# A change to a kernel

A Trainium2 kernel in raw Bass. Each change is traced through the code before it is run; then its result is given, and at the end why.

## The inputs

From the reference program:

~~~python
kernel_name = 'mk_seq_postln_d1_jaxref_r8_41e9c8'
~~~

The reference program's inputs, by name, type and shape:

~~~text
L0_attn_x: float32 [1, 2048, 128]
L0_attn_Wq: float32 [128, 128]
L0_attn_Wk: float32 [128, 128]
L0_attn_Wv: float32 [128, 128]
L0_ffn_wqkv: float32 [2, 128, 1536]
L0_ffn_q_scale: float32 [2, 64]
L0_ffn_k_scale: float32 [2, 64]
L0_ffn_wo: float32 [2, 512, 128]
L0_ffn_ln_g: float32 [2, 128]
L0_ffn_ln_b: float32 [2, 128]
L0_ffn_w1: float32 [2, 128, 682]
L0_ffn_b1: float32 [2, 682]
L0_ffn_w2: float32 [2, 341, 128]
L0_ffn_b2: float32 [2, 128]
~~~

## The kernel

This version passes the check below. Parts that the changes do not touch are left out, as marked.

~~~python
import concourse.bass as bass
from concourse import mybir
from contextlib import ExitStack
import numpy as np
P = 128
N = 2048
TILES = N // P
D = 128
DEPTH = 2
HEADS = 8
DH = 64
PAIRS = HEADS // 2
# ... lines 13 to 16 left out
GROUP = 512
GROUPS = N // GROUP
NEG = -3.0e38
EPS = 1e-5
HALVES = ((0, 64), (64, 128))
def build(nc, x, w_qkv1, rope1, w_qkv, q_scale, k_scale, w_o, ln_g, ln_b, w_1, b_1, w_2, b_2, xpos, out):
# ... lines 23 to 26 left out
    AX = mybir.AxisListType
    ctx = ExitStack()
    with ctx:
        def sb(name, shape, dt=F):
            return ctx.enter_context(nc.sbuf_tensor(name, shape, dt))
        def sem(name):
            return ctx.enter_context(nc.semaphore(name))
        ident = sb("ident", [P, P])
# ... lines 35 to 53 left out
        x_tok = flat[:, 0:N].rearrange("p (t d) -> p t d", d=D)
        w1st = flat[:, N:N + 5 * P].rearrange("p (a e) -> p a e", a=5)
        qk_all = sb("qk_all", [P, TILES, 2 * HEADS, DH])
        arena = qk_all[:].rearrange("p t h d -> p (t h d)")
        rope = arena[:, 0:2 * N].rearrange("p (a n) -> p a n", a=2)
        xt, qt, kt = (arena[:, N * a:N * (a + 1)] for a in (2, 3, 4))
        v1 = arena[:, 5 * N:6 * N].rearrange("p (t d) -> p t d", d=D)
        vx = arena[0:1, 6 * N:7 * N].rearrange("p (t d) -> p t d", d=D)
        rope_tmp = arena[:, 7 * N:7 * N + 2 * GROUP].rearrange("p (a n) -> p a n", a=2)
# ... lines 63 to 67 left out
        bias = sb("bias", [P, 2])
# ... lines 69 to 77 left out
        pbuf = big[:, 0:2 * N].rearrange("p (u n) -> p u n", u=2)
        ptb = big[:, 2 * N:2 * N + 1024].rearrange("p (b n) -> p b n", b=2)
        ptx = big[:, 2 * N + 1024:2 * N + 1152]
        sq = big[:, 0:2048].rearrange("p (u n) -> p u n", u=2)
        qn, ts, tc = (big[:, 1024 * a:1024 * (a + 1)].rearrange("p (h d) -> p h d", d=DH) for a in (0, 1, 2))
        qr, sc, pt2 = (big[:, 1024 * a:1024 * (a + 1)] for a in (2, 3, 4))
# ... lines 84 to 88 left out
        ot = sb("ot", [P, PAIRS, P])
        smax = sb("smax", [P, 8])
        ssum = sb("ssum", [P, 8])
# ... lines 92 to 94 left out
        rs = qk_all[:, 2:4, :, :].rearrange("p t h d -> p (t h d)")
        hn = qk_all[:, 4:6, :, :].rearrange("p t h d -> p (t h d)")
        sqf = qk_all[:, 6:8, :, :].rearrange("p t h d -> p (t h d)")
        ge = qk_all[:, 8:10, :, :].rearrange("p t h d -> p (t h d)")
        gu = qk_all[:, 10:12, :, :].rearrange("p t h d -> p (t h d)")
# ... lines 100 to 114 stand in the diff
        s_hs, s_proj, s_sq, s_qs, s_vsv, s_ks, s_ss = [sem(n) for n in (
            "hs_staged", "qkv_in_psum", "squared", "q_saved", "v_saved", "k_saved", "sumsq_made")]
# ... lines 117 to 124 stand in the diff
        s_vst = [sem("v_staged_0"), sem("v_staged_1")]
        s_cp, s_hc, s_sqf, s_vp2, s_ln, s_rs, s_hr, s_hn = [sem(n) for n in (
            "centred_in_psum", "centred_saved", "centred_squared", "var_in_psum", "var_log", "rstd_row", "hn_scaled", "hn_made")]
        s_g, s_a, s_ge, s_gu, s_y2, s_xf = [sem(n) for n in (
            "gate_in_psum", "value_in_psum", "gelu_made", "gated", "ffn_y", "ffn_out")]
        s_fs, s_ft, s_fo, s_out = sem("final_sum"), sem("final_in_psum"), sem("final_normed"), sem("out_written")
        def after(eng, semaphore, value):
            if not isinstance(value, int) or value > 0:
                eng.wait_ge(semaphore, value)
        def tiles_in_pairs(eng, first, loop_from, loop_to, last, step):
            for t in range(first, loop_from):
                step(t, t % 2)
            with eng.Fori(loop_from // 2, loop_to // 2) as pair:
                for u in range(2):
                    step(2 * pair + u, u)
            for t in range(loop_to, last):
                step(t, t % 2)
        def staged(l, t, u):
            layer = 16 * (3 * TILES // 2 - (1 - u))
# ... lines 144 to 158 stand in the diff
            for s, v in enumerate((q_scale, k_scale)):
                for l in range(DEPTH):
                    sp.dma_start(qkscale[:, l, s, :], v[l:l + 1, :].to_broadcast([P, DH])).then_inc(s_tab, 16)
            for l in range(DEPTH):
                sp.dma_start(wo[:, l], w_o[l].rearrange("(g p) n -> p g n", p=P)).then_inc(s_wrest, 16)
                sp.dma_start(w1[:, l], w_1[l]).then_inc(s_wrest, 16)
                for j, (c, m) in enumerate(CHUNKS):
                    sp.dma_start(w2[0:m, l, j, :], w_2[l, c:c + m, :]).then_inc(s_wrest, 16)
                    for ag in range(2):
                        sp.dma_start(b1[0:m, l, ag, j:j + 1],
# ... lines 169 to 176 stand in the diff
                    sp.dma_start(v_dram[bass.ds(t, 1)].rearrange("o p n -> p (o n)"), v_tmp[:, u, :]).then_inc(s_vout[u], 16)
                tiles_in_pairs(sp, 0, 2, TILES, TILES, write_v)
                for u in range(2):
                    sp.wait_ge(s_vout[u], 8 * TILES * (l + 1))
                def stage(t, u):
                    T = TILES * l + t
                    after(sp, s_pv, T - 1)
                    sp.dma_start(vs[:, u, :], v_dram[bass.ds(t, 1)].rearrange("o p n -> p (o n)")).then_inc(s_vst[u], 16)
                    sp.dma_start(vm[0:64, u, :], v_dram[bass.ds(t, 1), 0:64].rearrange("o p n -> p (o n)")).then_inc(s_vst[u], 16)
                    if not (isinstance(t, int) and t == 0):
                        sp.dma_start(vm[64:128, u, :], v_dram[bass.ds(t - 1, 1), 64:128].rearrange("o p n -> p (o n)")).then_inc(s_vst[u], 16)
                tiles_in_pairs(sp, 0, 2, TILES, TILES, stage)
            for j in range(GROUPS):
                sp.wait_ge(s_fo, 4 * (j + 1))
                sp.dma_start(out.rearrange("b (t p) d -> p (b t) d", p=P)[:, 4 * j:4 * j + 4, :],
                             y_out[:, 4 * j:4 * j + 4, :]).then_inc(s_out, 16)
            sp.wait_ge(s_out, 16 * GROUPS)
        @block.gpsimd
        def _(pool):
            g = nc.gpsimd
            steps = [0]
            def chain(ins):
                steps[0] += 1
                ins.then_inc(s_cchain, 1)
                pool.wait_ge(s_cchain, steps[0])
            chain(g.memset(ident[:], 0.0))
            chain(g.affine_select(out=ident[:], in_=ident[:], compare_op=ALU.not_equal, fill=1.0, base=0,
                                  pattern=[[-1, P]], channel_multiplier=1))
            chain(g.tensor_copy(ident_bf[:], ident[:]))
# ... lines 206 to 209 left out
            chain(g.tensor_scalar(centre[:], ident[:], -1.0 / D, None, ALU.add))
            for m in (mask2, mask2_first):
                chain(g.memset(m[:], 0.0))
                for a, b in HALVES:
# ... lines 214 to 226 left out
            for l in range(DEPTH):
                if l == 0:
                    pool.wait_ge(s_tab, 16 * 8)
                src = xa if l else x0
                if l:
                    pool.wait_ge(s_xf, 2 * GROUPS * l)
                else:
                    pool.wait_ge(s_x0, 2 * GROUPS)
                def stage_h(t, u):
                    T = TILES * l + t
                    after(pool, s_proj, 3 * (T - 1))
# ... lines 238 to 242 left out
                    for h in range(2):
                        o, i = slice(32 * h, 32 * h + 32), slice(32 * (1 - h), 32 * (1 - h) + 32)
# ... lines 245 to 247 left out
                tiles_in_pairs(pool, 0, 2, TILES, TILES, stage_h)
                pool.wait_ge(s_scaled, 3 * TILES * (l + 1))
                def front(t, T):
                    pool.wait_ge(s_qn, T + 1)
                    after(pool, s_tt, 2 * T)
                    g.tensor_tensor(tc.rearrange("p (s h) d -> p s h d", s=2), qn.rearrange("p (s h) d -> p s h d", s=2),
                                    scaled[:, 0, :, bass.ds(t, 1), :].to_broadcast([P, 2, HEADS, DH]),
                                    ALU.mult).then_inc(s_tc, 1)
                def step(t, u):
                    T = TILES * l + t
                    if not (isinstance(t, int) and t + 1 >= TILES):
                        front(t + 1, T + 1)
                    if not (isinstance(t, int) and t < 0):
                        pool.wait_ge(s_inv, T + 1)
                        after(pool, s_pt, 2 * (T - 1))
                        g.tensor_tensor(pr[:, u, :].rearrange("p (b k) -> p b k", b=8), sc.rearrange("p (b k) -> p b k", b=8),
                                        sinv[:, :, None].to_broadcast([P, 8, P]), ALU.mult).then_inc(s_pn, 1)
                tiles_in_pairs(pool, -1, 2, TILES - 2, TILES, step)
        @block.tensor
# ... lines 267 to 298 stand in the diff
                for c in range(0, n, 512):
                    m = min(512, n - c)
                    mm(ps[:, c // 512, 0:m], qt[:, P * i:P * (i + 1)], kt[:, c:c + m], start=True,
                       stop=c // 512 not in masked, skip_group_check=True)
                ins = mm(ps[:, d // 512, d % 512:d % 512 + P], ident_bf[:], mask1[:, 0:P], start=False, stop=True, skip_group_check=True)
# ... lines 304 to 349 stand in the diff
                pe.wait_ge(s_ln1, t + 1)
                ins = tr(ps[:, t // 4, P * (t % 4):P * (t % 4 + 1)], x_tok[:, t, :], ident[:])
                if t % 4 == 3:
                    ins.then_inc(s_x0p, 1)
            for l in range(DEPTH):
                pe.wait_ge(s_wqkv, 16)
                if l == 0:
                    pe.wait_ge(s_x0, 2 * GROUPS)
                def project(t, u):
                    T = TILES * l + t
                    pe.wait_ge(s_hs, T + 1)
                    after(pe, s_vsv, T - 1)
                    after(pe, s_ks, T - 1)
                    for a in range(3):
                        mm(ps[:, 3 * u + a, :], hs[:, u, :], wqkv[:, l, INNER * a:INNER * (a + 1)], start=True, stop=True).then_inc(s_proj, 1)
                tiles_in_pairs(pe, 0, 2, TILES, TILES, project)
# ... lines 366 to 372 stand in the diff
                        for g in range(PAIRS):
# ... lines 374 to 380 stand in the diff
                           start=True, stop=False, skip_group_check=True)
                    pe.wait_ge(s_kev, T + 1)
                    pe.wait_ge(s_qev, T + 1)
                    even = kring[:, :, 0:4:3, :] if u == 0 else kring[:, :, 1:3, :]
                    odd = kring[:, :, u:u + 3:2, :]
                    for g in range(PAIRS):
                        for w, keys in enumerate((even, odd)):
                            c = 256 * (g % 2) + P * w
                            ins = mm(ps[:, 2 + g // 2, c:c + P], qbd[:, g, w].rearrange("p h q -> p (h q)"), keys[:, g],
                                     start=False, stop=True, skip_group_check=True)
                    ins.then_inc(s_s, 1)
                def outputs(t, T, u):
                    pe.wait_ge(s_pn, T + 1)
                    after(pe, s_xb, 2 * T)
                    for b in range(2):
                        for a in range(4):
                            c = 512 * b + P * a
                            ins = tr(ps[:, 4 + b, P * a:P * (a + 1)], pr[:, u, c:c + P], ident[:])
                        ins.then_inc(s_pt, 1)
                    pe.wait_ge(s_vst[u], staged(l, t, u))
                    after(pe, s_oe, 2 * T)
                    for b in range(2):
                        pe.wait_ge(s_pte, 2 * T + b + 1)
                        for a in range(4):
                            g, w = 2 * b + a // 2, a % 2
                            c = 512 * b + P * a
# ... lines 407 to 423 stand in the diff
                        pe.wait_ge(s_xb, 2 * (TILES * l + 4 * j + 4))
                        if j >= 2:
                            pe.wait_ge(s_sqf, J - 1)
                            pe.wait_ge(s_hc, J - 1)
                        mm(ps[:, j % 2, :], centre[:], xb[:, GROUP * j:GROUP * (j + 1)], start=True, stop=True).then_inc(s_cp, 1)
                    if j:
                        J = GROUPS * l + j - 1
                        pe.wait_ge(s_sqf, J + 1)
                        mm(ps[:, 2 + j - 1, :], average[:], sqf[:, GROUP * (j - 1):GROUP * j], start=True, stop=True).then_inc(s_vp2, 1)
                pe.wait_ge(s_ln, l + 1)
                for j in range(GROUPS):
                    J = GROUPS * l + j
                    pe.wait_ge(s_hn, J + 1)
                    for c, (o, m) in enumerate(CHUNKS):
                        after(pe, s_gu, 3 * (J - 1) + c + 1)
                        mm(ps[0:m, 2 * c, :], w1[:, l, HID + o:HID + o + m], hn[:, GROUP * j:GROUP * (j + 1)],
                           start=True, stop=True).then_inc(s_g, 1)
                        mm(ps[0:m, 2 * c + 1, :], w1[:, l, o:o + m], hn[:, GROUP * j:GROUP * (j + 1)],
                           start=True, stop=True).then_inc(s_a, 1)
                    after(pe, s_xf, 2 * J)
                    for c, (o, m) in enumerate(CHUNKS):
                        pe.wait_ge(s_gu, 3 * J + c + 1)
                        ins = mm(ps[:, 6, :], w2[0:m, l, c, :], gu[0:m, GROUP * c:GROUP * (c + 1)],
                                 start=c == 0, stop=c == len(CHUNKS) - 1)
                    ins.then_inc(s_y2, 1)
            for t in range(TILES):
                pe.wait_ge(s_fs, 2 * (t // 4 + 1))
                ins = tr(ps[:, t // 4, P * (t % 4):P * (t % 4 + 1)], fin[:, P * t:P * (t + 1)], ident[:])
                if t % 4 == 3:
                    ins.then_inc(s_ft, 1)
        @block.scalar
        def _(act):
            act_fn = nc.scalar.activation
# ... lines 457 to 480 stand in the diff
                        act.wait_ge(s_t1, ends1[i - 2])
# ... lines 482 to 489 stand in the diff
                act.wait_ge(s_x0p, j + 1)
                act_fn(x0[0:64, GROUP * j:GROUP * (j + 1)], ps[0:64, j, :], ACT.Copy).then_inc(s_x0, 1)
            for l in range(DEPTH):
                def project(t, u):
                    T = TILES * l + t
                    qk = qk_all[:, bass.ds(t, 1), :, :].rearrange("p o h d -> p (o h d)")
                    act.wait_ge(s_proj, 3 * T + 1)
                    after(act, s_ss, T - 1)
                    act_fn(sq[:, u, 0:INNER], ps[:, 3 * u, :], ACT.Square).then_inc(s_sq, 1)
                    act_fn(qk[:, 0:INNER], ps[:, 3 * u, :], ACT.Copy).then_inc(s_qs, 1)
                    act.wait_ge(s_proj, 3 * T + 3)
                    after(act, s_vout[u], 8 * (T - u))
                    act_fn(v_tmp[:, u, :], ps[:, 3 * u + 2, :],
                           ACT.Copy).then_inc(s_vsv, 1)
                    act.wait_ge(s_ks, T + 1)
                    act_fn(sq[:, u, INNER:2 * INNER], qk[:, INNER:2 * INNER], ACT.Square).then_inc(s_sq, 1)
                tiles_in_pairs(act, 0, 2, TILES, TILES, project)
                act.wait_ge(s_nm, l + 1)
                act_fn(ssm[:], ssm[:], ACT.Sqrt).then_inc(s_nq, 1)
                def transposed(t, T, u):
                    act.wait_ge(s_tt, 2 * T + 1)
                    act_fn(kring[:, :, u:u + 3:2, :], ps[:, 0, :].rearrange("p (g a k) -> p g a k", g=PAIRS, a=2),
                           ACT.Copy).then_inc(s_kev, 1)
                    act.wait_ge(s_tt, 2 * T + 2)
                    for h, (a, b) in enumerate(HALVES):
                        ins = act_fn(qbd[a:b, :, :, h, :], ps[a:b, 1, :].rearrange("p (g w q) -> p g w q", g=PAIRS, w=2), ACT.Copy)
# ... lines 516 to 540 stand in the diff
                    J = GROUPS * l + j
                    act.wait_ge(s_cp, J + 1)
                    act_fn(hc[:, GROUP * j:GROUP * (j + 1)], ps[:, j % 2, :], ACT.Copy).then_inc(s_hc, 1)
                    act_fn(sqf[:, GROUP * j:GROUP * (j + 1)], ps[:, j % 2, :], ACT.Square).then_inc(s_sqf, 1)
                act.wait_ge(s_vp2, GROUPS * (l + 1))
                act_fn(rs, ps[:, 2:6, :].rearrange("p b n -> p (b n)"), ACT.Ln, bias=eps[:, 0:1]).then_inc(s_ln, 1)
                act.wait_ge(s_ln, l + 1)
                act_fn(rs, rs, ACT.Exp, scale=-0.5).then_inc(s_rs, 1)
                for j in range(GROUPS):
                    J = GROUPS * l + j
                    for c, (o, m) in enumerate(CHUNKS):
                        act.wait_ge(s_g, 3 * J + c + 1)
                        after(act, s_gu, 3 * (J - 1) + c + 1)
                        act_fn(ge[0:m, GROUP * c:GROUP * (c + 1)], ps[0:m, 2 * c, :], ACT.Gelu,
                               bias=b1[0:m, l, 1, c:c + 1]).then_inc(s_ge, 1)
            act.wait_ge(s_ve, 2)
            act_fn(std[:], std[:], ACT.Sqrt).then_inc(s_sd, 1)
        @block.vector
# ... lines 559 to 573 stand in the diff
                    v.tensor_tensor(dst[:, part], rope_tmp[:, 0, :], rope_tmp[:, 1, :], ALU.add).then_inc(s_qkt, 1)
            def maximum1(i):
                dve.wait_ge(s_s1, i + 1)
                after(dve, s_e1, i - 1)
                v.tensor_reduce(nmax[:, i % 2:i % 2 + 1], ps[:, 0:4, :].rearrange("p b n -> p (b n)")[:, 0:keys1(i)],
                                AX.X, ALU.max, negate=True).then_inc(s_m1, 1)
                dve.wait_ge(s_m1, i + 1)
                v.tensor_scalar(bias[:, i % 2:i % 2 + 1], nmax[:, i % 2:i % 2 + 1], SCALE1, None, ALU.mult).then_inc(s_b1, 1)
            def residual1(i):
                v.reciprocal(rinv[:, i % 2:i % 2 + 1], rsum[:, i % 2:i % 2 + 1]).then_inc(s_ri1, 1)
                dve.wait_ge(s_ri1, i + 1)
                dve.wait_ge(s_pv1, ends1[i])
                v.scalar_tensor_tensor(x_tok[:, i, :], ps[:, 6 + i % 2, 0:P], rinv[:, i % 2:i % 2 + 1], x_tok[:, i, :],
                                       ALU.mult, ALU.add).then_inc(s_o1, 1)
                dve.wait_ge(s_o1, i + 1)
                v.bn_stats(stats[:, i, :], x_tok[:, i, :]).then_inc(s_bs, 1)
                dve.wait_ge(s_bs, i + 1)
                v.bn_aggr(mean_var[:, i, :], stats[:, i, :]).then_inc(s_ba, 1)
            def inverse_std(n):
                dve.wait_ge(s_ba, TILES * n)
                v.tensor_scalar(std[:], mean_var[:, :, 1], EPS, None, ALU.add).then_inc(s_ve, 1)
# ... lines 595 to 604 stand in the diff
            for t in range(TILES):
                v.tensor_scalar(x_tok[:, t, :], x_tok[:, t, :], mean_var[:, t, 0:1], rstd[:, t:t + 1],
                                ALU.subtract, ALU.mult).then_inc(s_ln1, 1)
            for j in range(GROUPS):
                dve.wait_ge(s_x0p, j + 1)
                v.tensor_copy(x0[64:128, GROUP * j + 1:GROUP * (j + 1) + 1], ps[64:128, j, :]).then_inc(s_x0, 1)
            for l in range(DEPTH):
                src = xa if l else x0
                def project(t, u):
# ... lines 614 to 618 left out
                    v.tensor_reduce(ss[:, bass.ds(t, 1), :].rearrange("p o h -> p (o h)"), sq[:, u, :].rearrange("p (h d) -> p h d", d=DH),
                                    AX.X, ALU.add).then_inc(s_ss, 1)
                tiles_in_pairs(dve, 0, 2, TILES, TILES, project)
# ... lines 622 to 629 left out
                def front(t, T):
                    after(dve, s_tc, T)
                    after(dve, s_ts, 2 * T)
                    v.tensor_tensor(qn, qk_all[:, bass.ds(t, 1), :, :].rearrange("p o h d -> p (o h) d"),
                                    rn[:, bass.ds(t, 1), :].rearrange("p o h -> p (o h)")[:, :, None].to_broadcast([P, 2 * HEADS, DH]),
                                    ALU.mult).then_inc(s_qn, 1)
                    dve.wait_ge(s_qn, T + 1)
                    after(dve, s_qr, T)
                    qh, th = (z.rearrange("p (s h) d -> p s h d", s=2) for z in (qn, ts))
                    for h in range(2):
                        o, i = slice(32 * h, 32 * h + 32), slice(32 * (1 - h), 32 * (1 - h) + 32)
                        v.tensor_tensor(th[:, :, :, o], qh[:, :, :, i],
                                        scaled[:, 1, :, bass.ds(t, 1), o].to_broadcast([P, 2, HEADS, 32]),
                                        ALU.mult).then_inc(s_ts, 1)
                def rotate(t, T):
# ... lines 645 to 665 stand in the diff
                        c = bass.ds(P * t + h, P)
# ... lines 667 to 685 stand in the diff
                    J = GROUPS * l + j
                    part = slice(GROUP * j, GROUP * (j + 1))
                    dve.wait_ge(s_hc, J + 1)
                    v.tensor_tensor(hn[:, part], hc[:, part], rs[:, part], ALU.mult).then_inc(s_hr, 1)
                    dve.wait_ge(s_hr, J + 1)
                    v.tensor_scalar(hn[:, part], hn[:, part], cols[:, l, 0:1], cols[:, l, 1:2], ALU.mult, ALU.add).then_inc(s_hn, 1)
                for j in range(GROUPS):
                    J = GROUPS * l + j
                    for c, (o, m) in enumerate(CHUNKS):
                        dve.wait_ge(s_a, 3 * J + c + 1)
                        dve.wait_ge(s_ge, 3 * J + c + 1)
                        after(dve, s_y2, J)
                        v.scalar_tensor_tensor(gu[0:m, GROUP * c:GROUP * (c + 1)], ps[0:m, 2 * c + 1, :], b1[0:m, l, 0, c:c + 1],
                                               ge[0:m, GROUP * c:GROUP * (c + 1)], ALU.add, ALU.mult).then_inc(s_gu, 1)
                    dve.wait_ge(s_y2, J + 1)
                    for h, (a, b) in enumerate(HALVES):
                        part = slice(GROUP * j + h, GROUP * (j + 1) + h)
                        v.scalar_tensor_tensor(xa[a:b, part], ps[a:b, 6, :], cols[a:b, l, 2:3], xb[a:b, part],
                                               ALU.add, ALU.add).then_inc(s_xf, 1)
                    if l == DEPTH - 1:
                        dve.wait_ge(s_xf, 2 * J + 2)
                        for h, (a, b) in enumerate(HALVES):
                            part = slice(GROUP * j + h, GROUP * (j + 1) + h)
                            v.tensor_tensor(fin[a:b, GROUP * j:GROUP * (j + 1)], xa[a:b, part], x0[a:b, part],
                                            ALU.add).then_inc(s_fs, 1)
# ... lines 711 to 717 left out
            for t in range(TILES):
                v.tensor_scalar(y_out[:, t, :], tile(t), mean_var[:, t, 0:1], rstd[:, t:t + 1],
                                ALU.subtract, ALU.mult).then_inc(s_fo, 1)
def rope_constants():
    i = np.arange(D // 2, dtype=np.float32)
    theta = np.power(np.float32(10000.0), (np.float32(-2.0) * i / np.float32(D)).astype(np.float32)).astype(np.float32)
    angle = np.arange(N, dtype=np.float32)[:, None] * theta[None, :]
    cos, sin = np.cos(angle).astype(np.float32), np.sin(angle).astype(np.float32)
    sign = np.where(np.arange(D) % 2 == 0, -1.0, 1.0).astype(np.float32)
    return np.ascontiguousarray(np.stack([np.repeat(cos, 2, 1).T, (np.repeat(sin, 2, 1) * sign).T]))
def xpos_constants():
    f = np.float32
    half = np.arange(0, DH, 2, dtype=f)
    inv = (f(1.0) / np.power(f(10000.0), half / f(DH))).astype(f)
    t = np.arange(N, dtype=f)
# ... lines 733 to 735 left out
    scale = np.power(base[None, :], power[:, None]).astype(f)
    both = lambda a: np.concatenate([a, a], -1).astype(f)
    cos, sin, scale = both(np.cos(freqs)), both(np.sin(freqs)), both(scale)
    sign = np.where(np.arange(DH) < DH // 2, -1.0, 1.0).astype(f)
    return np.ascontiguousarray(np.stack([cos * scale * f(8), sin * scale * sign * f(8), cos / scale, sin / scale * sign]))
def kernel(L0_attn_x, L0_attn_Wq, L0_attn_Wk, L0_attn_Wv, L0_ffn_wqkv, L0_ffn_q_scale, L0_ffn_k_scale, L0_ffn_wo,
# ... lines 742 to 756 left out
    for name, a in arrays.items():
        a = np.ascontiguousarray(np.asarray(a))
        feeds[f"in_{name}"] = a
        args.append(nc.dram_tensor(f"in_{name}", a.shape, mybir.dt.from_np(a.dtype), kind="ExternalInput").ap())
# ... lines 761 to 764 left out
~~~

## The check

Each version is built for the chip and then run in the instruction-level simulator with its race detector on. The run must end, and the outputs must be finite and agree with the reference within bounds. A version can fail by a data race, a semaphore race, a deadlock, NaN or inf, wrong values, a read of memory that it has not written, or a refusal by the build. The simulator fills memory that was never written with NaN and refuses most reads of bytes that still belong to an earlier tile. The race detector takes semaphore waits and drains, with what follows from them, as order. Queue order serves between TensorE's matmuls and transposes, except in the row-tile case below; on another engine it does not order a compute instruction's write after an earlier compute instruction's read, whatever the distance. It also counts as data races, when nothing orders them, two engines on one PSUM bank and 32-partition quadrant, reads included; two matmuls from different row tiles of one tiling mode into one bank and quadrant; and two Pool instructions in which different Q7 cores both read or both write the same 16 partitions, the cores being counted from each operand's start partition. A wait on an engine's compute instruction covers its earlier compute instructions. Most reads of SBUF or PSUM bytes last written under another tensor's name are refused, padding included.

## Change 1, to the kernel above

~~~diff
--- before.py
+++ after.py
@@ -100,15 +100,16 @@
         fin = qk_all[:, 12:14, :, :].rearrange("p t h d -> p (t h d)")
         y_out = qk_all[:, 14:16, :, :].rearrange("p t h d -> p (t h d)").rearrange("p (t d) -> p t d", d=D)
         ps = ctx.enter_context(nc.psum_tensor("ps", [P, 8, 512], F))
-        s_x, s_w1st, s_rope, s_wqkv, s_wrest, s_tab = [sem(n) for n in (
-            "x_loaded", "w1st_loaded", "rope_loaded", "wqkv_loaded", "wrest_loaded", "tables_loaded")]
+        s_x, s_rope = [[sem(f"{n}_loaded_{j}") for j in range(GROUPS)] for n in ("x", "rope")]
+        s_w1st, s_wqkv, s_wrest, s_tab = [sem(n) for n in ("w1st_loaded", "wqkv_loaded", "wrest_loaded", "tables_loaded")]
         s_const, s_cchain, s_scaled = sem("constants_made"), sem("constants_step"), sem("tables_scaled")
         s_xtp, s_xt = sem("xt_in_psum"), sem("xt_saved")
         s_qkp, s_rc, s_rsn, s_qkt = sem("qk_in_psum"), sem("rope_cos"), sem("rope_sin"), sem("qk_roped")
         s_vp, s_v = sem("v1_in_psum"), sem("v1_saved")
-        s_vx = sem("v1_rows_moved")
+        s_vx = [sem(f"v1_rows_moved_{j}") for j in range(GROUPS)]
         s_s1, s_m1, s_b1, s_e1 = sem("scores1"), sem("max1"), sem("bias1"), sem("exp1")
-        s_t1, s_te1, s_pv1, s_ri1, s_o1 = sem("p1_transposed"), sem("pt1_saved"), sem("out1"), sem("rinv1"), sem("res1")
+        s_t1, s_pv1, s_ri1, s_o1 = sem("p1_transposed"), sem("out1"), sem("rinv1"), sem("res1")
+        s_te1 = {"scalar": sem("pt1_saved_by_scalar"), "vector": sem("pt1_saved_by_vector")}
         s_bs, s_ba, s_sd, s_rd, s_ln1 = sem("bn_stats"), sem("bn_aggr"), sem("std_made"), sem("rstd_made"), sem("normed")
         s_ve, s_eps = sem("var_eps"), sem("eps_made")
         s_x0p, s_x0, s_xac = sem("x0_in_psum"), sem("x0_saved"), sem("xa_copied")
@@ -117,8 +118,8 @@
         s_nm, s_nq, s_nr = sem("norm_clipped"), sem("norm_rooted"), sem("norm_inverted")
         s_qn, s_tc, s_ts, s_qr = sem("qk_normed"), sem("times_cos"), sem("times_sin"), sem("qk_rotated")
         s_tt, s_kev, s_qev = sem("qk_transposed"), sem("kt_saved"), sem("qt_saved")
-        s_s, s_mx, s_sub, s_exp, s_sum, s_inv, s_pn = [sem(n) for n in (
-            "scores", "score_max", "score_shifted", "score_exp", "exp_sum", "exp_inv", "probs")]
+        s_s, s_mx, s_exp, s_inv, s_pn = [sem(n) for n in (
+            "scores", "score_max", "score_exp", "exp_inv", "probs")]
         s_pt, s_pte, s_pv, s_oe, s_y, s_xb = [sem(n) for n in (
             "probs_transposed", "pt_saved", "pv_in_psum", "ot_saved", "attn_y", "xb_made")]
         s_vout = [sem("v_written_0"), sem("v_written_1")]
@@ -144,15 +145,44 @@
             return layer * l + 24 * (t - u) + (48 if u else 32)
         def keys1(i):
             return min(P * (i + 1) + 1, N)
-        ends1 = list(np.cumsum([len(range(0, i + 1, 4)) + (keys1(i) > P * (i + 1)) for i in range(TILES)]).tolist())
+        LOTS = []
+        ends1 = []
+        by = {"scalar": 0, "vector": 0}
+        for i in range(TILES):
+            lots = [list(range(k, min(k + 4, i + 1))) for k in range(0, i + 1, 4)]
+            lots += [None] * (keys1(i) > P * (i + 1))
+            for n, keys in enumerate(lots):
+                who = "scalar" if n < 2 else "vector"
+                by[who] += 1
+                LOTS.append((i, keys, who, by[who]))
+            ends1.append(len(LOTS))
+        def lots_of(i):
+            return range(ends1[i - 1] if i else 0, ends1[i])
+        def await_saved1(eng, lot):
+            if lot >= 0:
+                _, _, who, count = LOTS[lot]
+                eng.wait_ge(s_te1[who], count)
+        def save1(eng, copy, lot):
+            _, keys, who, _ = LOTS[lot]
+            eng.wait_ge(s_t1, lot + 1)
+            after(eng, s_pv1, lot - 1)
+            if keys is None:
+                ins = copy(ptx[0:1, :], ps[0:1, 4 + lot % 2, 0:P])
+            else:
+                m = P * len(keys)
+                ins = copy(ptb[:, lot % 2, 0:m], ps[:, 4 + lot % 2, 0:m])
+            ins.then_inc(s_te1[who], 1)
         SCALE1 = 1.0 / float(np.sqrt(np.float32(D)))
         block = ctx.enter_context(nc.Block())
         @block.sync
         def _(sp):
-            sp.dma_start(x_tok[:], x.rearrange("b (t p) d -> p (b t) d", p=P)).then_inc(s_x, 16)
-            sp.dma_start(w1st[:], w_qkv1.rearrange("a p e -> p a e")).then_inc(s_w1st, 16)
-            for c in range(2):
-                sp.dma_start(rope[:, c, :], rope1[c]).then_inc(s_rope, 16)
+            for j in range(GROUPS):
+                sp.dma_start(x_tok[:, 4 * j:4 * j + 4, :], x.rearrange("b (t p) d -> p (b t) d", p=P)[:, 4 * j:4 * j + 4, :]).then_inc(s_x[j], 16)
+                if j == 0:
+                    sp.dma_start(w1st[:], w_qkv1.rearrange("a p e -> p a e")).then_inc(s_w1st, 16)
+            for j in range(GROUPS):
+                part = slice(GROUP * j, GROUP * (j + 1))
+                sp.dma_start(rope[:, :, part], rope1.rearrange("a p n -> p a n")[:, :, part]).then_inc(s_rope[j], 16)
             sp.dma_start(wqkv[:], w_qkv.rearrange("l p n -> p l n")).then_inc(s_wqkv, 16)
             for s in range(4):
                 sp.dma_start(table[:, s, :, :], xpos[s].rearrange("(t p) d -> p t d", p=P)).then_inc(s_tab, 16)
@@ -169,8 +199,9 @@
                                      b_1[l, ag * HID + c:ag * HID + c + m].rearrange("(p o) -> p o", o=1)).then_inc(s_wrest, 16)
                 for j, v in enumerate((ln_g, ln_b, b_2)):
                     sp.dma_start(cols[:, l, j:j + 1], v[l].rearrange("(p o) -> p o", o=1)).then_inc(s_wrest, 16)
-            sp.wait_ge(s_v, 4)
-            sp.dma_start(vx[0:1, :, :], v1[0:1, :, :]).then_inc(s_vx, 16)
+            for j in range(GROUPS):
+                sp.wait_ge(s_v, j + 1)
+                sp.dma_start(vx[0:1, 4 * j:4 * j + 4, :], v1[0:1, 4 * j:4 * j + 4, :]).then_inc(s_vx[j], 16)
             for l in range(DEPTH):
                 def write_v(t, u):
                     sp.wait_ge(s_vsv, TILES * l + t + 1)
@@ -267,32 +298,33 @@
         def _(pe):
             mm, tr = nc.tensor.matmul, nc.tensor.transpose
             pe.wait_ge(s_const, 1)
-            pe.wait_ge(s_x, 16)
             for t in range(TILES):
+                pe.wait_ge(s_x[t // 4], 16)
                 ins = tr(ps[:, t // 4, P * (t % 4):P * (t % 4 + 1)], x_tok[:, t, :], ident[:])
                 if t % 4 == 3:
                     ins.then_inc(s_xtp, 1)
             pe.wait_ge(s_w1st, 16)
-            for j in range(GROUPS):
+            def project1(j):
                 pe.wait_ge(s_xt, j + 1)
+                if j >= 2:
+                    i = 4 * (j - 1)
+                    for lot in lots_of(i - 2):
+                        await_saved1(pe, lot)
+                    pe.wait_ge(s_o1, i - 1)
                 for s in range(2):
-                    n = 2 * j + s
-                    after(pe, s_rsn, n - 1)
+                    after(pe, s_rsn, 2 * j + s - 1)
                     for r in range(2):
-                        ins = mm(ps[:, 4 + 2 * (n % 2) + r, :], w1st[:, 2 * s + r, :], xt[:, GROUP * j:GROUP * (j + 1)],
+                        ins = mm(ps[:, 4 + 2 * s + r, :], w1st[:, 2 * s + r, :], xt[:, GROUP * j:GROUP * (j + 1)],
                                  start=True, stop=True)
                     ins.then_inc(s_qkp, 1)
-            for t in range(TILES):
-                ins = mm(ps[:, t // 4, P * (t % 4):P * (t % 4 + 1)], xt[:, P * t:P * (t + 1)], w1st[:, 4, :], start=True, stop=True)
-                if t % 4 == 3:
-                    ins.then_inc(s_vp, 1)
-            lots = 0
+                pe.wait_ge(s_rsn, 2 * j + 1)
+                for a in range(4):
+                    t = 4 * j + a
+                    ins = mm(ps[:, 4, P * a:P * (a + 1)], xt[:, P * t:P * (t + 1)], w1st[:, 4, :], start=True, stop=True)
+                ins.then_inc(s_vp, 1)
             def scores1(i):
-                if i == 0:
-                    pe.wait_ge(s_v, 4)
-                    pe.wait_ge(s_qkt, 2 * GROUPS)
-                else:
-                    pe.wait_ge(s_e1, i)
+                pe.wait_ge(s_qkt, 4 if i < 3 else 2 * min(GROUPS, (i + 1) // 4 + 1))
+                after(pe, s_e1, i)
                 n = keys1(i)
                 d, e = P * i, min(P * (i + 1), n)
                 masked = (d // 512, (n - 1) // 512)
@@ -304,46 +336,50 @@
                 if n > e:
                     ins = mm(ps[:, e // 512, e % 512:e % 512 + 1], ident_bf[:], mask1[:, P:P + 1], start=False, stop=True, skip_group_check=True)
                 ins.then_inc(s_s1, 1)
+            def transpose1(lot):
+                i, keys, _, _ = LOTS[lot]
+                await_saved1(pe, lot - 2)
+                bank = 4 + lot % 2
+                if keys is None:
+                    ins = tr(ps[0:1, bank, 0:P], pbuf[:, i % 2, P * (i + 1):P * (i + 1) + 1], ident[:])
+                else:
+                    for a, k in enumerate(keys):
+                        ins = tr(ps[:, bank, P * a:P * (a + 1)], pbuf[:, i % 2, P * k:P * (k + 1)], ident[:])
+                ins.then_inc(s_t1, 1)
+            def product1(lot):
+                i, keys, _, _ = LOTS[lot]
+                await_saved1(pe, lot)
+                if keys is None:
+                    pe.wait_ge(s_vx[(i + 1) // 4], 16)
+                    ins = mm(ps[:, 6 + i % 2, 0:P], ptx[0:1, :], vx[0:1, i + 1, :], start=False, stop=True)
+                else:
+                    for a, k in enumerate(keys):
+                        ins = mm(ps[:, 6 + i % 2, 0:P], ptb[:, lot % 2, P * a:P * (a + 1)], v1[:, k, :],
+                                 start=k == 0, stop=lot == ends1[i] - 1 and a == len(keys) - 1)
+                ins.then_inc(s_pv1, 1)
             def output1(i):
-                nonlocal lots
                 pe.wait_ge(s_e1, i + 1)
-                first = True
-                groups = [list(range(k, min(k + 4, i + 1))) for k in range(0, i + 1, 4)]
-                extra = keys1(i) > P * (i + 1)
-                if extra:
-                    groups.append(None)
-                def transpose(group):
-                    nonlocal lots
-                    after(pe, s_te1, lots - 1)
-                    bank = 4 + lots % 2
-                    if group is None:
-                        ins = tr(ps[0:1, bank, 0:P], pbuf[:, i % 2, P * (i + 1):P * (i + 1) + 1], ident[:])
-                    else:
-                        for a, k in enumerate(group):
-                            ins = tr(ps[:, bank, P * a:P * (a + 1)], pbuf[:, i % 2, P * k:P * (k + 1)], ident[:])
-                    ins.then_inc(s_t1, 1)
-                    lots += 1
-                    return lots - 1
-                def product(group, lot, start, stop):
-                    pe.wait_ge(s_te1, lot + 1)
-                    if group is None:
-                        pe.wait_ge(s_vx, 16)
-                        ins = mm(ps[:, 6 + i % 2, 0:P], ptx[0:1, :], vx[0:1, i + 1, :], start=False, stop=True)
-                    else:
-                        for a, k in enumerate(group):
-                            ins = mm(ps[:, 6 + i % 2, 0:P], ptb[:, lot % 2, P * a:P * (a + 1)], v1[:, k, :],
-                                     start=start and a == 0, stop=stop and a == len(group) - 1)
-                    return ins
+                pe.wait_ge(s_v, i // 4 + 1)
+                if i % 4 == 3 and i < TILES - 1:
+                    pe.wait_ge(s_rsn, 2 * min(GROUPS, (i + 5) // 4))
+                    pe.wait_ge(s_v, min(GROUPS, (i + 5) // 4))
+                if i == 0:
+                    pe.wait_ge(s_rsn, 4)
+                    pe.wait_ge(s_v, 2)
                 after(pe, s_o1, i - 1)
-                lot = transpose(groups[0])
-                for n, group in enumerate(groups):
-                    after_this = transpose(groups[n + 1]) if n + 1 < len(groups) else None
-                    ins = product(group, lot, n == 0, n == len(groups) - 1)
-                    ins.then_inc(s_pv1, 1)
-                    lot = after_this
+                lots = list(lots_of(i))
+                transpose1(lots[0])
+                for lot in lots:
+                    if lot != lots[-1]:
+                        transpose1(lot + 1)
+                    product1(lot)
+            for j in range(2):
+                project1(j)
             for i in range(TILES + 1):
                 if i < TILES:
                     scores1(i)
+                if i and i % 4 == 0 and i // 4 + 1 < GROUPS:
+                    project1(i // 4 + 1)
                 if i:
                     output1(i - 1)
             for t in range(TILES):
@@ -366,7 +402,7 @@
                 pe.wait_ge(s_vsv, TILES * (l + 1))
                 pe.wait_ge(s_ks, TILES * (l + 1))
                 pe.wait_ge(s_wrest, 16 * 28)
-                def scores(t, T, u):
+                def transposes(t, T, u):
                     pe.wait_ge(s_qr, T + 1)
                     after(pe, s_qev, T)
                     for s, bank in ((1, 0), (0, 1)):
@@ -374,7 +410,8 @@
                             c = INNER * s + P * g
                             ins = tr(ps[:, bank, P * g:P * (g + 1)], qr[:, c:c + P], ident[:])
                         ins.then_inc(s_tt, 1)
-                    after(pe, s_sub, T)
+                def scores(t, T, u):
+                    after(pe, s_exp, 8 * T)
                     first = isinstance(t, int) and t == 0
                     for b in range(2):
                         mm(ps[:, 2 + b, :], ident_bf[:], (mask2_first if first else mask2)[:].rearrange("p g w a k -> p (g w a k)"),
@@ -407,17 +444,23 @@
                             ins = mm(ps[:, 6 + b, P * a:P * (a + 1)], (vs if w else vm)[:, u, P * g:P * (g + 1)], pt2[:, c:c + P],
                                      start=True, stop=True)
                     ins.then_inc(s_pv, 1)
+                def project_out(t, T):
                     pe.wait_ge(s_oe, 2 * T + 2)
                     for g in range(PAIRS):
                         ins = mm(ps[:, 4, 0:P], wo[:, l, g, :], ot[:, g, :], start=g == 0, stop=g == PAIRS - 1)
                     ins.then_inc(s_y, 1)
                 def step(t, u):
                     T = TILES * l + t
-                    if not (isinstance(t, int) and t >= TILES):
+                    exact = isinstance(t, int)
+                    if not (exact and t >= TILES):
+                        transposes(t, T, u)
+                    if not (exact and t < 2):
+                        project_out(t - 2, T - 2)
+                    if not (exact and t >= TILES):
                         scores(t, T, u)
-                    if not (isinstance(t, int) and t < 1):
+                    if not (exact and not 1 <= t <= TILES):
                         outputs(t - 1, T - 1, 1 - u)
-                tiles_in_pairs(pe, 0, 2, TILES, TILES + 1, step)
+                tiles_in_pairs(pe, 0, 2, TILES, TILES + 2, step)
                 for j in range(GROUPS + 1):
                     if j < GROUPS:
                         J = GROUPS * l + j
@@ -457,24 +500,17 @@
             for j in range(GROUPS):
                 act.wait_ge(s_xtp, j + 1)
                 act_fn(xt[:, GROUP * j:GROUP * (j + 1)], ps[:, j, :], ACT.Copy).then_inc(s_xt, 1)
-            for j in range(GROUPS):
+            def save_v1(j):
                 act.wait_ge(s_vp, j + 1)
-                act_fn(v1[:, 4 * j:4 * j + 4, :].rearrange("p t d -> p (t d)"), ps[:, j, :], ACT.Copy).then_inc(s_v, 1)
-            lots = 0
-            def save1(i):
-                nonlocal lots
-                groups = [min(4, i + 1 - k) for k in range(0, i + 1, 4)]
-                if keys1(i) > P * (i + 1):
-                    groups.append(0)
-                for m in groups:
-                    act.wait_ge(s_t1, lots + 1)
-                    after(act, s_pv1, lots - 1)
-                    if m:
-                        act_fn(ptb[:, lots % 2, 0:P * m], ps[:, 4 + lots % 2, 0:P * m], ACT.Copy).then_inc(s_te1, 1)
-                    else:
-                        act_fn(ptx[0:1, :], ps[0:1, 4 + lots % 2, 0:P], ACT.Copy).then_inc(s_te1, 1)
-                    lots += 1
+                act_fn(v1[:, 4 * j:4 * j + 4, :].rearrange("p t d -> p (t d)"), ps[:, 4, :], ACT.Copy).then_inc(s_v, 1)
+            for j in range(2):
+                save_v1(j)
             for i in range(TILES + 1):
+                if i and i % 4 == 0 and i // 4 + 1 < GROUPS:
+                    save_v1(i // 4 + 1)
+                if i:
+                    for lot in lots_of(i - 1)[:2]:
+                        save1(act, lambda o, x: act_fn(o, x, ACT.Copy), lot)
                 if i < TILES:
                     act.wait_ge(s_b1, i + 1)
                     if i >= 2:
@@ -482,8 +518,6 @@
                         act.wait_ge(s_ri1, i - 1)
                     act_fn(pbuf[:, i % 2, 0:keys1(i)], ps[:, 0:4, :].rearrange("p b n -> p (b n)")[:, 0:keys1(i)], ACT.Exp,
                            bias=bias[:, i % 2:i % 2 + 1], scale=SCALE1, accum_out=rsum[:, i % 2:i % 2 + 1]).then_inc(s_e1, 1)
-                if i:
-                    save1(i - 1)
             act.wait_ge(s_ve, 1)
             act_fn(std[:], std[:], ACT.Sqrt).then_inc(s_sd, 1)
             for j in range(GROUPS):
@@ -516,25 +550,25 @@
                         if h:
                             ins.then_inc(s_qev, 1)
                 def exponentials(t, T, u):
-                    act.wait_ge(s_sub, T + 1)
-                    act_fn(sc, sc, ACT.Exp).then_inc(s_exp, 1)
-                def outputs(t, T, u):
+                    act.wait_ge(s_mx, T + 1)
+                    after(act, s_pn, T)
+                    after(act, s_inv, T)
+                    for c in range(8):
+                        act_fn(sc[:, P * c:P * (c + 1)], ps[:, 2 + c // 4, P * (c % 4):P * (c % 4 + 1)], ACT.Exp,
+                               bias=smax[:, c:c + 1], accum_out=ssum[:, c:c + 1]).then_inc(s_exp, 1)
+                def save_pt(t, T, u):
                     after(act, s_pv, T)
                     for b in range(2):
                         act.wait_ge(s_pt, 2 * T + b + 1)
                         act_fn(pt2[:, 512 * b:512 * (b + 1)], ps[:, 4 + b, :], ACT.Copy).then_inc(s_pte, 1)
-                    act.wait_ge(s_pv, T + 1)
-                    after(act, s_y, T)
-                    for h, (a, b) in enumerate(HALVES):
-                        o = ps[a:b, 6:8, :].rearrange("p b (g w h q) -> p (b g w) h q", g=2, w=2, h=2)
-                        act_fn(ot[a:b].rearrange("p g (w q) -> p (g w) q", w=2), o[:, :, h, :], ACT.Copy).then_inc(s_oe, 1)
                 def step(t, u):
                     T = TILES * l + t
-                    if not (isinstance(t, int) and t >= TILES):
+                    exact = isinstance(t, int)
+                    if not (exact and t >= TILES):
                         transposed(t, T, u)
-                    if not (isinstance(t, int) and t < 1):
-                        outputs(t - 1, T - 1, 1 - u)
-                    if not (isinstance(t, int) and t >= TILES):
+                    if not (exact and t < 1):
+                        save_pt(t - 1, T - 1, 1 - u)
+                    if not (exact and t >= TILES):
                         exponentials(t, T, u)
                 tiles_in_pairs(act, 0, 2, TILES, TILES + 1, step)
                 for j in range(GROUPS):
@@ -559,15 +593,15 @@
         def _(dve):
             v = nc.vector
             v.memset(eps[:], EPS).then_inc(s_eps, 1)
-            dve.wait_ge(s_rope, 32)
-            for j in range(GROUPS):
+            def rope1_chunk(j):
                 part = slice(GROUP * j, GROUP * (j + 1))
+                dve.wait_ge(s_rope[j], 16)
                 for s, dst in enumerate((qt, kt)):
                     n = 2 * j + s
                     dve.wait_ge(s_qkp, n + 1)
                     after(dve, s_qkt, n)
                     for r in range(2):
-                        v.tensor_tensor(rope_tmp[:, r, :], ps[:, 4 + 2 * (n % 2) + r, :], rope[:, r, part],
+                        v.tensor_tensor(rope_tmp[:, r, :], ps[:, 4 + 2 * s + r, :], rope[:, r, part],
                                         ALU.mult).then_inc(s_rsn if r else s_rc, 1)
                     dve.wait_ge(s_rc, n + 1)
                     dve.wait_ge(s_rsn, n + 1)
@@ -595,10 +629,16 @@
                 dve.wait_ge(s_sd, n)
                 v.reciprocal(rstd[:], std[:]).then_inc(s_rd, 1)
                 dve.wait_ge(s_rd, n)
+            for j in range(2):
+                rope1_chunk(j)
             for i in range(TILES + 1):
                 if i < TILES:
                     maximum1(i)
+                if i and i % 4 == 0 and i // 4 + 1 < GROUPS:
+                    rope1_chunk(i // 4 + 1)
                 if i:
+                    for lot in lots_of(i - 1)[2:]:
+                        save1(dve, v.tensor_copy, lot)
                     dve.wait_ge(s_e1, i)
                     residual1(i - 1)
             inverse_std(1)
@@ -645,21 +685,20 @@
                     dve.wait_ge(s_ts, 2 * T + 2)
                     dve.wait_ge(s_tc, T + 1)
                     v.tensor_tensor(qr, tc.rearrange("p h d -> p (h d)"), ts.rearrange("p h d -> p (h d)"), ALU.add).then_inc(s_qr, 1)
-                def shift_scores(t, T, u):
+                def maximum(t, T, u):
                     s3 = ps[:, 2:4, :].rearrange("p b (c k) -> p (b c) k", c=4)
                     dve.wait_ge(s_s, T + 1)
-                    after(dve, s_sub, T)
-                    v.tensor_reduce(smax[:], s3, AX.X, ALU.max).then_inc(s_mx, 1)
-                    dve.wait_ge(s_mx, T + 1)
+                    v.tensor_reduce(smax[:], s3, AX.X, ALU.max, negate=True).then_inc(s_mx, 1)
+                def invert_sums(t, T, u):
+                    dve.wait_ge(s_exp, 8 * T + 8)
                     after(dve, s_pn, T)
-                    v.tensor_tensor(sc.rearrange("p (c k) -> p c k", c=8), s3, smax[:, :, None].to_broadcast([P, 8, P]),
-                                    ALU.subtract).then_inc(s_sub, 1)
-                def sums(t, T, u):
-                    dve.wait_ge(s_exp, T + 1)
-                    after(dve, s_inv, T)
-                    v.tensor_reduce(ssum[:], sc.rearrange("p (c k) -> p c k", c=8), AX.X, ALU.add).then_inc(s_sum, 1)
-                    dve.wait_ge(s_sum, T + 1)
                     v.reciprocal(sinv[:], ssum[:]).then_inc(s_inv, 1)
+                def save_out(t, T, u):
+                    dve.wait_ge(s_pv, T + 1)
+                    after(dve, s_y, T)
+                    for h, (a, b) in enumerate(HALVES):
+                        o = ps[a:b, 6:8, :].rearrange("p b (g w h q) -> p (b g w) h q", g=2, w=2, h=2)
+                        v.tensor_copy(ot[a:b].rearrange("p g (w q) -> p (g w) q", w=2), o[:, :, h, :]).then_inc(s_oe, 1)
                 def residual(t, T):
                     dve.wait_ge(s_y, T + 1)
                     for h, (a, b) in enumerate(HALVES):
@@ -667,19 +706,22 @@
                         v.tensor_tensor(xb[a:b, c], ps[a:b, 4, 0:P], src[a:b, c], ALU.add).then_inc(s_xb, 1)
                 def step(t, u):
                     T = TILES * l + t
-                    ahead = not (isinstance(t, int) and t + 1 >= TILES)
-                    now = not (isinstance(t, int) and not 0 <= t < TILES)
+                    exact = isinstance(t, int)
+                    ahead = not (exact and t + 1 >= TILES)
+                    now = not (exact and not 0 <= t < TILES)
+                    if not (exact and t < 2):
+                        residual(t - 2, T - 2)
                     if ahead:
                         front(t + 1, T + 1)
                     if now:
-                        shift_scores(t, T, u)
+                        maximum(t, T, u)
                     if ahead:
                         rotate(t + 1, T + 1)
+                    if not (exact and not 1 <= t <= TILES):
+                        save_out(t - 1, T - 1, 1 - u)
                     if now:
-                        sums(t, T, u)
-                    if not (isinstance(t, int) and t < 1):
-                        residual(t - 1, T - 1)
-                tiles_in_pairs(dve, -1, 2, TILES - 2, TILES + 1, step)
+                        invert_sums(t, T, u)
+                tiles_in_pairs(dve, -1, 2, TILES - 2, TILES + 2, step)
                 dve.wait_ge(s_rs, l + 1)
                 dve.wait_ge(s_wrest, 16 * 28)
                 for j in range(GROUPS):
~~~

### Trace

1. Hunks in order.
 - Semaphores: `s_x`, `s_rope` and `s_vx` become four each; `s_te1` splits by scalar and vector; `s_sub` and `s_sum` go.
 - `LOTS`, `lots_of` and `await_saved1` are new helpers over `ptb`, `ptx` and banks 4-5; `ends1` and `save1` are rebuilt.
 - Sync loads `x_tok` and `rope` in four parts and moves `vx` in four parts.
 - TensorE: `project1(j)` puts q/k products in banks 4-7 and v1 in bank 4 (v1 used banks 0-3 before). Two calls come up front and two inside the loop. `output1` is rebuilt.
 - TensorE, layers: `transposes`, `scores`, `project_out` and `outputs` are split; the output projection comes two steps late.
 - ScalarE: `save_v1` reads bank 4; it saves the first two lots of each tile; eight exponentials read PSUM with bias `smax` and sums in `ssum`.
 - VectorE: `rope1_chunk` is interleaved, later lots are saved here, `maximum` negates, and `invert_sums` and `save_out` are new.

2. Loads. Each of `s_x[j]`, `s_rope[j]` and `s_vx[j]` receives one DMA of 16 and is waited at 16. Per the Trainium skill's DMA page, only the full 16 shows that all data landed, and one semaphore per transfer keeps that meaning. Transpose t waits `s_x[t // 4]`, and `x_tok[:, t]` lies in part t // 4. `rope1_chunk(j)` waits `s_rope[j]` for `part` j. `product1` waits `s_vx[(i + 1) // 4]` for row i+1. These close.

3. Lots by hand. Tile 0: keys [0] and None, lots 0 and 1, `ends1[0]` = 2. Tiles 1, 2 and 3 end at 4, 6 and 8, all scalar. Tile 4 has two key lots and None: lots 8 and 9 scalar, lot 10 vector, count 1. Tile 15 has four key lots and no None. `await_saved1` waits on the count of the lot's own engine, and each engine saves in lot order, so the count identifies the lot. Before reuse of bank 4 + lot % 2, `transpose1` awaits lot - 2. Before rewriting `ptb[:, lot % 2]`, `save1` waits `s_pv1` at lot - 1, meaning lot - 2 was multiplied. `ptx` is used once per tile, and the same wait covers its previous product. The chain closes.

4. `project1(0)`. It waits `s_xt` ≥ 1. The thresholds `2*0+0-1` = -1 and 0 are dropped by `after`. It writes q to banks 4-5 and k to banks 6-7. Then `pe.wait_ge(s_rsn, 1)`: the VectorE multiplies on banks 4 and 5 for q are finished, so bank 4 may take v1. Four matmuls write `ps[:, 4, ...]`, and the last increments `s_vp` to 1. Bank 4 is free of VectorE here, so this part closes.

5. `project1(1)`, issued directly after. Its waits are `s_xt` ≥ 2; then, `j >= 2` being false, neither saved lots nor `s_o1`; then for s = 0 `after(pe, s_rsn, 1)`, already met in step 4. Next comes `mm(ps[:, 4 + 2 * s + r, :]...)` with s = 0, r = 0, a write over all of bank 4.
 Question: has the v1 result of chunk 0 left bank 4? Its reader is `save_v1(0)` on ScalarE: `act.wait_ge(s_vp, j + 1)`, then `act_fn(v1[:, 0:4...], ps[:, 4, :], ACT.Copy).then_inc(s_v, 1)`. Only `s_v` ≥ 1 reports that read.

6. Test for an indirect order. `s_xt` ≥ 2 is raised by ScalarE's second xt copy, which stands before `save_v1(0)` on that queue and says nothing about it. `s_rsn` ≥ 1 comes from VectorE's chunk 0, which waits only on `s_rope[0]`, `s_qkp` and its own steps, never on `s_v`. The first `s_v` wait on TensorE is in `output1(0)`, after both `project1` calls. The printed lines of `project1` are complete and contain no other wait. So nothing orders the ScalarE read of bank 4, partitions 0-127, before TensorE's next write there.
 The Trainium skill's PSUM page says that TensorE writing and ScalarE reading the same bank and quadrant collide without arbitration. The copy is released by the last v1 matmul, and the overwriting matmul follows that matmul with its waits already met. The two would overlap, and the missing order exists on every schedule.

7. Loop use of `project1`. At loop i = 4, j = 2: it awaits lots of tile 2 and `s_o1` ≥ 3, so banks 4-7 are released by earlier tiles, and `s_v` ≥ 2 was waited in `output1(0)`. The entry closes. Afterwards `output1(3)` runs: `s_rsn` ≥ 2 * min(4, (3+5)//4) = 4, and `s_v` ≥ 2. Chunk 2 would need `s_rsn` 6 and `s_v` 3. Lot 6 transposes into bank 4 with only lot 4 awaited, while `save_v1(2)` reads bank 4. `s_e1` ≥ 4 belongs to an exponential earlier on ScalarE than that save. This is a second unordered pair. Loop i = 8 repeats it: `output1(7)` waits 6 and 3 where chunk 3 gives 8 and 4.

8. Could a hang come first? `scores1(0)` needs `s_qkt` ≥ 4, from two VectorE chunks fed by `project1(0)` and `project1(1)`; neither depends on later TensorE work. `scores1(4)` needs 4 and `scores1(7)` needs 6; chunk 2 sits in VectorE's iteration 4, after `maximum1(4)`, which needs only `scores1(4)`. No cycle appears.

9. Layer attention. `exponentials` waits `s_mx` T+1, `s_pn` T and `s_inv` T, which protect `sc` and `ssum`. `scores` waits `s_exp` 8T, after which banks 2-3 and `smax` are free. `save_out` waits `s_pv` T+1 and `s_y` T; `outputs` waits `s_oe` 2T for banks 6-7 and `s_xb` 2T for bank 4. `project_out(t - 2)` writes bank 4 after `s_oe`, which follows `s_pv` and thus the `s_pte` saves. Trips: TensorE runs 0, 1, the loop 2-15, then 16 and 17; guards exclude scores at 16 and outputs at 17. Engines and memories are legal: VectorE and ScalarE read PSUM, with fp32 scalar operands of [P, 1]. These close.

10. Ranking: the bank 4 overwrite between `project1(0)`'s v1 and `project1(1)`'s q is met first and lacks an order on any schedule; the loop's bank 4 reuse is a later instance. Wrong v1 values could follow, but the race detector should report the unordered PSUM access first. The forecast is a data race.

Verdict before the run: it fails with a data race (chance of passing: 3 in 100).

### Result

The version failed with a data race.

~~~text
PsumBankConflict: PSUM bank conflict (core 0): Activation READ(ps) and the earlier PE WRITE(ps) both use PSUM bank 4, partitions 0-31, and nothing orders them: the earlier instruction is PE instruction #25 and engine Activation is only synchronized with PE instructions through #24.
Prior Instruction I-804 :  PE Matmult wait:S[rope_sin]>=1 out=[dt.float32@ps_set+2048:[[4096, 128], [1, 512]]] in=[dt.float32@qk_all_set+4608:[[16384, 128], [1, 512]], dt.float32@scaled_set+2048:[[4096, 128], [1, 128]]] start_tensor_calc=True stop_tensor_calc=True tile_size=(128, 128) tile_position=(0, 0) 
Current Instruction I-2253 : ACT Activation wait:S[v1_in_psum]>=1 out=[dt.float32@qk_all_set+10240:[[16384, 128], [1, 512]]] in=[dt.float32@ps_set+2048:[[4096, 128], [1, 512]], 0, 1, 0] func=ActivationFunctionType.Copy  update:S[v1_saved]++1
~~~

## Trying a fix

Steps 5 and 6 found this: PE #25, `project1(1)`'s first matmul (`rope_sin` ≥ 1), overwrites bank 4 while I-2253, `save_v1(0)`, is synchronized only through #24. `project1` needs `s_v` ≥ j. Step 7's later pair needs thresholds 6, 3 and 8, 4.

~~~diff
--- before.py
+++ after.py
@@ -307,4 +307,5 @@
             def project1(j):
                 pe.wait_ge(s_xt, j + 1)
+                after(pe, s_v, j)
                 if j >= 2:
                     i = 4 * (j - 1)
@@ -362,6 +363,6 @@
                 pe.wait_ge(s_v, i // 4 + 1)
                 if i % 4 == 3 and i < TILES - 1:
-                    pe.wait_ge(s_rsn, 2 * min(GROUPS, (i + 5) // 4))
-                    pe.wait_ge(s_v, min(GROUPS, (i + 5) // 4))
+                    pe.wait_ge(s_rsn, 2 * min(GROUPS, (i + 9) // 4))
+                    pe.wait_ge(s_v, min(GROUPS, (i + 9) // 4))
                 if i == 0:
                     pe.wait_ge(s_rsn, 4)
~~~

`s_v` ≥ j puts each earlier v1 copy before the next q write. In `output1(3)` and `output1(7)` the new thresholds cover chunks 2 and 3, and `output1(11)` asks only for 8 and 4. A deadlock is the new risk, but `save_v1(2)` and `rope1_chunk(2)` both precede the lot saves on their queues and need only `project1(2)`, already issued. A hidden fault in the rebuilt layer attention remains possible; its printed waits close. Chance of passing: 85 in 100.

The patched version passed the check.

The run confirms that the version with both hunks passes; the patched version was not run on a chip. The patch cures the fault with real order. It gives up the overlap of `project1(1)` with the first v1 copy, and of `output1(3)` and `output1(7)` with the next chunk's reads. The threshold hunk was not tested alone. The forecast's "need only `project1(2)`" is false: `rope1_chunk(2)` also waits `s_rope[2]`.

## Why change 1 failed

The rule: two engines using one PSUM bank and quadrant with no order between them is a conflict. It comes from the message, and the Trainium skill's PSUM page agrees.

Before the change, v1 went to banks 0-3, and `scores1(0)` waited `s_v` ≥ 4 before writing there.

The fault is real on a chip: the collision can spoil the ScalarE read, and bank 4 could be overwritten before it is copied (not run).

The trace in hindsight. Steps 5 and 6 decided it, and they hold: they name the pair that the run reported and rule out `s_xt` and `s_rsn` as orders.

Step 7's second fault is consistent with the code, but the failing run stopped earlier, so no run showed it. The patched version does not have it: (3 + 9) // 4 = 3 gives `s_rsn` ≥ 6 and `s_v` ≥ 3 in `output1(3)`.

Steps 8 and 9 found no cycle and no fault in the layers. The failing run ended before the layers; the patched version leaves their lines unaltered and passes, which agrees with both steps. No deciding step rested on left-out lines.

To carry over. When a change moves a matmul result into a PSUM bank that the next call of the same routine reuses, check that its first write there is ordered after the bank's last reader, by a wait on that reader's semaphore or by another wait that implies it. A wait on the readers of the bank's earlier contents is not enough.
